# A change to a kernel

A Trainium2 kernel in Tile. Each change is traced through the code before it is run; then its result is given, and at the end why.

## The inputs

From the reference program:

~~~python
kernel_name = 'mk_gnn_preln_d2_gnn_r16_6fbc54'
~~~

The reference program's inputs, by name, type and shape:

~~~text
x: float32 [6250, 64]
src: int32 [200000]
dst: int32 [200000]
edge_attr_16: float32 [200000, 16]
L0_gnn_Wl1: float32 [64, 64]
L0_gnn_Wr1: float32 [64, 64]
L0_gnn_a1: float32 [4, 16]
L0_gnn_b1: float32 [64]
L0_gnn_Wl2: float32 [64, 64]
L0_gnn_Wr2: float32 [64, 64]
L0_gnn_a2: float32 [4, 16]
L0_gnn_b2: float32 [64]
L0_gnn_Wl3: float32 [64, 64]
L0_gnn_Wr3: float32 [64, 64]
L0_gnn_a3: float32 [4, 16]
L0_gnn_b3: float32 [64]
L1_gnn_W_edge: float32 [64, 16]
L1_gnn_b_edge: float32 [64]
L1_gnn_W1: float32 [64, 64]
L1_gnn_b1: float32 [64]
L1_gnn_gamma: float32 [64]
L1_gnn_beta: float32 [64]
L1_gnn_W2: float32 [64, 64]
L1_gnn_b2: float32 [64]
~~~

## The kernel

This version passes the check below. Parts that the changes do not touch are left out, as marked.

~~~python
import math
from contextlib import ExitStack
import concourse.bass as bass
import concourse.tile as tile
from concourse import mybir
from concourse.masks import make_identity
F32 = mybir.dt.float32
BF = mybir.dt.bfloat16
F8 = mybir.dt.float8e4
I32 = mybir.dt.int32
U32 = mybir.dt.uint32
AF = mybir.ActivationFunctionType
ALU = mybir.AluOpType
AX = mybir.AxisListType
ET = mybir.EngineType
P = 128
N = 6250
E = 200000
C = 64
H = 4
O = 16
DE = 16
NB = (N + P - 1) // P
# ... lines 24 to 28 left out
T = 34
WB = 2
# ... lines 31 to 34 left out
QC = [30, 18, 16, 15, 15, 14, 14, 13, 13, 12, 12, 12, 12, 11, 11, 11, 11, 10, 10, 10, 10, 10, 9,
      9, 9, 9, 9, 8, 8, 8, 8, 8, 7, 7, 7, 7, 7, 6, 6, 6, 6, 6, 5, 5, 5, 4, 4, 3, 3]
QX = max(QC)
QM = max(QC[1:])
W = C + H
RW = 3 * W
SX = T + QX
QO = 4
LO = QO + QX
CO = LO + T // 2
R2 = CO + SX // 2 + 1
KB = 15
PG_N = 7
NPG = (T + PG_N - 1) // PG_N
def degree_caps():
# ... lines 50 to 59 left out
    for b in range(NB):
        for k in range(159):
            mu = N * over[k]
            sd = math.sqrt(mu * (1.0 - over[k]))
            if mu < 2e-3 or (b > 0 and mu + 5.0 * sd <= b * P):
                caps.append(k)
                break
    return caps
CAPS = degree_caps()
DMX = max(CAPS)
GROUPS = [(0, 5), (5, 14), (14, 24), (24, 36), (36, NB)]
# ... lines 71 to 82 stand in the diff
for _b in range(NB):
    QOFF.append(QOFF[-1] + QC[_b])
QTOT = QOFF[-1]
def gnn_kernel(tc, a, out, dbg=None):
    with ExitStack() as ctx:
        _gnn(ctx, tc, tc.nc, a, out, dbg)
def _gnn(ctx, tc, nc, a, out, dbg):
    def pool(name, bufs, **kw):
        return ctx.enter_context(tc.tile_pool(name=name, bufs=bufs, **kw))
    PS = bass.MemoryType.PSUM
    dram = pool("dram", 1, space=bass.MemoryType.DRAM)
# ... lines 94 to 99 left out
    def scatter(table, idx, i, group):
        s = nc.gpsimd.indirect_dma_start(
            out=table, out_offset=bass.IndirectOffsetOnAxis(ap=idx, axis=0),
            in_=i, in_offset=None,
        )
        s = getattr(s, "ins", s)
        tc.declare_no_dep(s, group=group, reason="disjoint rows")
        tc.add_to_no_dep_group(group, s)
    tabs = [dram.tile([NP, RW], F32, name=f"tab{l}") for l in range(4)]
    tabv = [t.rearrange("n (k c) -> (n k) c", k=3) for t in tabs]
    xxr = dram.tile([NP, C + W], F32, name="xxr")
    rec_d = dram.tile([NP, 4], I32, name="rec_d")
    cod_d = [dram.tile([P, T + QC[b]], BF, name=f"cod_d{b}") for b in range(NB)]
    ea_d = dram.tile([NB, P, P // 2 * 3 * DE], BF, name="ea_d")
    y1_d = dram.tile([C, NP], F32, name="y1_d")
    h_d = dram.tile([NB, P, C], F32, name="h_d")
    x2_d = dram.tile([NB, P, C], F32, name="x2_d")
    rec2_d = dram.tile([NP, R2], I32, name="rec2_d")
    loc_d = dram.tile([NB, T, P], BF, name="loc_d")
# ... lines 119 to 125 stand in the diff
    nc.vector.tensor_copy(identb, ident)
    epsc = const.tile([P, 1], F32, name="epsc")
    nc.gpsimd.memset(epsc, 1e-5)
    bbc = const.tile([P, 3, C], F32, name="bbc")
    for l in range(3):
        nc.scalar.dma_start(bbc[:, l, :], a[f"L0_gnn_b{l + 1}"].partition_broadcast(P))
    bebc = const.tile([P, C], F32, name="bebc")
    b2bc = const.tile([P, C], F32, name="b2bc")
    nc.scalar.dma_start(bebc, a["L1_gnn_b_edge"].partition_broadcast(P))
    nc.scalar.dma_start(b2bc, a["L1_gnn_b2"].partition_broadcast(P))
    colp = const.tile([C, 5], F32, name="colp")
    for i, n in enumerate(("L1_gnn_b1", "L1_gnn_gamma", "L1_gnn_beta", "L0_gnn_b1", "L0_gnn_b2")):
# ... lines 138 to 143 left out
    rexp = const.tile([T, 2, P], BF, name="rexp")
    ip = const.tile([P, WB], F32, name="ip")
    recS = const.tile([P, NB, 4], I32, name="recS")
    degs = const.tile([P, NB], F32, name="degs")
    rec2 = const.tile([P, NB, 4], I32, name="rec2")
    rptr = const.tile([P, NB], I32, name="rptr")
    wedge = const.tile([6 * DE, C], BF, name="wedge")
# ... lines 151 to 153 left out
    padm = const.tile([P, 1], F32, name="padm")
    padr = const.tile([P, W], F32, name="padr")
    def layer_norm_relu(pl, xin, o, nb, nm):
        st = pl.tile([P, nb, 4], F32, tag="ln_st", name=f"st{nm}")
        sq = pl.tile([P, nb, C], F32, tag="ln_sq", name=f"sq{nm}")
        nc.vector.tensor_reduce(st[:, :, 0], xin, AX.X, ALU.add)
        nc.vector.tensor_scalar(st[:, :, 0], st[:, :, 0], 1.0 / C, None, ALU.mult)
        nc.vector.tensor_tensor(o, xin, st[:, :, 0:1].to_broadcast([P, nb, C]), ALU.subtract)
        nc.vector.tensor_tensor(sq, o, o, ALU.mult)
        nc.vector.tensor_reduce(st[:, :, 1], sq, AX.X, ALU.add)
        nc.scalar.activation(st[:, :, 2], st[:, :, 1], AF.Sqrt, bias=epsc, scale=1.0 / C)
        nc.vector.reciprocal(st[:, :, 3], st[:, :, 2])
        nc.vector.scalar_tensor_tensor(
            o, o, 0.0, st[:, :, 3:4].to_broadcast([P, nb, C]), ALU.max, ALU.mult
        )
    def split(ro, src_ps, tmp):
        rb = ro[:, W:W + 3 * W // 2].bitcast(BF).rearrange("p (s c) -> p s c", s=3)
        nc.scalar.copy(rb[:, 0, :], src_ps)
        nc.scalar.copy(ro[:, 0:W], src_ps)
        nc.vector.tensor_tensor(tmp, ro[:, 0:W], rb[:, 0, :], ALU.subtract)
        nc.scalar.copy(rb[:, 1, :], tmp)
        nc.vector.tensor_tensor(rb[:, 2, :], tmp, rb[:, 1, :], ALU.subtract)
    with ExitStack() as sx:
        sp = sx.enter_context(tc.tile_pool(name="sp", bufs=1))
        sw = sx.enter_context(tc.tile_pool(name="sw", bufs=2))
        pp = sx.enter_context(tc.tile_pool(name="pp", bufs=2, space=PS))
        pk = sx.enter_context(tc.tile_pool(name="pk", bufs=1, space=PS))
        ax = ExitStack()
        sa = ax.enter_context(tc.tile_pool(name="sa", bufs=1))
        saw = ax.enter_context(tc.tile_pool(name="saw", bufs=2))
# ... lines 184 to 201 left out
        iob = sp.tile([P, P], BF, name="iob")
        iof = sp.tile([P, P], F32, name="iof")
        lt = sp.tile([P, P], BF, name="lt")
# ... lines 205 to 227 left out
        nc.vector.tensor_scalar(hd, hd, float(O - 1), None, ALU.is_le)
# ... lines 229 to 350 left out
        def ranks(val, nm, rkp):
            v = sp.tile([P, NB], F32, name=f"rv{nm}")
            nc.vector.tensor_scalar(v, val, float(P - 1), None, ALU.min)
            oh = rkp.tile([P, NB, P], BF, tag="rk_oh", name=f"rk_oh{nm}")
# ... lines 355 to 404 left out
        if True:
# ... lines 406 to 410 left out
            tv = tabs[0].rearrange("(p b) c -> p b c", p=P)
            for b in range(NB):
# ... lines 413 to 416 left out
                po = pt[:, 256:256 + 2 * W]
# ... lines 418 to 453 left out
        for gi, (b0, b1) in enumerate(GROUPS):
            D = -(-CAPS[b0] // 8) * 8
# ... lines 456 to 556 left out
            nc.vector.tensor_scalar(
                picks[:, b0:b1, :], y, (1 << KB) - 1, None, ALU.bitwise_and
# ... lines 559 to 562 left out
        nc.vector.tensor_reduce(L, has_, AX.X, ALU.add)
        nc.vector.tensor_tensor(L, degs, L, ALU.subtract)
# ... lines 565 to 572 left out
        codes = recb[:, :, CO:CO + SX // 2].bitcast(BF)
        at = sb.tile([P, NB, T], I32, name="at")
        nc.vector.tensor_scalar(at, picks, P - 1, None, ALU.bitwise_and)
        nc.vector.tensor_scalar(codes[:, :, 0:T], at, -1.0, None, ALU.add)
        li = sb.tile([P, NB, QX], I32, name="li")
        nc.vector.tensor_copy(li, lv[:, :, 0:QX])
        nc.vector.tensor_scalar(at[:, :, 0:QX], li, P - 1, None, ALU.bitwise_and)
        nc.vector.tensor_scalar(codes[:, :, T:SX], at[:, :, 0:QX], -1.0, None, ALU.add)
        lz = sb.tile([P, NB, QX], I32, name="lz")
        nc.vector.tensor_scalar(lz, li, 0.0, float(N + P), ALU.is_equal, ALU.mult)
        nc.vector.tensor_scalar(li, li, 7, None, ALU.logical_shift_right)
        nc.vector.scalar_tensor_tensor(li, li, -float(P), lz, ALU.add, ALU.add)
        rows(recb[:, :, QO:QO + QX], li, 3.0, sb, [P, NB, QX], "li")
# ... lines 586 to 595 left out
        nc.vector.tensor_tensor(
            picks, picks, wp[:, None, :].to_broadcast([P, NB, T]), ALU.bitwise_xor
        )
        nc.vector.tensor_scalar(picks, picks, 7, None, ALU.logical_shift_right)
        nc.vector.tensor_tensor(recb[:, :, LO:CO].bitcast(BF), picks, none, ALU.add)
        for b in range(NB):
            scatter(rec2_d, rr2[:, b:b + 1], recb[:, b, :], "rec2")
        rs = sb.tile([P, NB, R2], I32, name="rs")
        nc.sync.dma_start(rs, rec2_d.rearrange("(p b) f -> p b f", p=P))
        nc.vector.tensor_copy(rec2, rs[:, :, 0:4])
        nc.vector.tensor_copy(rptr, rs[:, :, R2 - 1])
        for b in range(NB):
            nc.scalar.dma_start(
                cod_d[b], rs[:, b, CO:CO + SX // 2].bitcast(BF)[:, 0:T + QC[b]]
# ... lines 610 to 612 left out
        for b0 in range(0, NB, 8):
            nb = min(8, NB - b0)
            pl_ = pp.tile([T, 8, P], BF, tag="pt", name=f"plo{b0}")
            for b in range(nb):
                nc.tensor.transpose(
                    pl_[:, b, :], rs[:, b0 + b, LO:CO].bitcast(BF), identb
                )
            lo_s = sw.tile([T, 8, P], BF, tag="lo_s", name=f"lo_s{b0}")
            nc.scalar.copy(lo_s[:, :nb, :], pl_[:, :nb, :])
            ms_s = sw.tile([T, 8, P], BF, tag="ms_s", name=f"ms_s{b0}")
# ... lines 623 to 625 left out
            nc.sync.dma_start(loc_d[b0:b0 + nb].rearrange("b t n -> t b n"), lo_s[:, :nb, :])
            nc.sync.dma_start(msk_d[b0:b0 + nb].rearrange("b t n -> t b n"), ms_s[:, :nb, :])
        capr = sb.tile([1, 2, NB], F32, name="capr")
        for i, caps in enumerate((CAPS, QC)):
            b = 0
            while b < NB:
# ... lines 632 to 634 left out
                nc.gpsimd.memset(capr[:, i, b:e], float(caps[b]))
# ... lines 636 to 638 left out
        nc.vector.tensor_tensor(viol[:, 1, :], rec2[0:1, :, 2], capr[:, 1, :], ALU.is_gt)
        flag = sb.tile([1, 1], F32, name="flag")
        nc.vector.tensor_reduce(flag, viol, AX.XY, ALU.add)
        nc.vector.tensor_copy(flagi, flag)
        if dbg is not None:
            nc.sync.dma_start(dbg["rs"], rs)
            nc.sync.dma_start(dbg["recS"], recS)
            nc.sync.dma_start(dbg["flag"], flagi)
# ... lines 647 to 701 stand in the diff
                        ALU.is_equal,
                    )
            def keep_one_hot(i):
                nc.gpsimd.dma_start(
                    oh_d[ORDER[i]], st[i]["oh"].rearrange("p k t n -> p (k t n)")
                )
# ... lines 708 to 714 stand in the diff
                s, b = st[i], ORDER[i]
                for j in range(j0, min(j1, QC[b])):
                    gather(s["gq"][:, j, :], tabv[l], qidx[:, QOFF[b] + j:QOFF[b] + j + 1])
            def own(i):
                s, b = st[i], ORDER[i]
                xg = s["xg"] = wk.tile([P, C + W], F32, tag="xg", name=f"xg{l}_{i}", bufs=5)
                gather(xg, xxr.rearrange("n (k c) -> (n k) c", k=3), rec2[:, b, 1:2])
                nc.sync.dma_start(x_d[b], xg[:, 0:C])
            def pgather(i, k_):
                s = st[i]
                if k_ == 0:
                    s["g"] = gp.tile([P, T, W], F32, tag="g", name=f"g{l}_{i}", bufs=3)
                t0 = k_ * PG_N
                n = min(PG_N, T - t0)
                pp = s["pp"] = pg.tile([P, PG_N, W], F32, tag="pp", name=f"pp{l}_{i}_{k_}")
                for t in range(t0, t0 + n):
                    for k in range(WB):
                        for x in range(3):
                            nc.tensor.matmul(
                                pp[:, t - t0, :], s["oh"][:, k, t, :], tb[:, WL[t] + k, x, :],
                                start=(k == 0 and x == 0), stop=(k == WB - 1 and x == 2),
                            )
                nc.scalar.copy(s["g"][:, t0:t0 + n, :], pp[:, :n, :])
# ... lines 738 to 747 stand in the diff
                )
                nc.vector.tensor_tensor(
                    z[:, T:S, :], s["gq"][:, :q, 0:C], xr.to_broadcast([P, q, C]), ALU.add
                )
                s["lt"] = plt.tile([P, 3, P], F32, tag="lt", name=f"lt{l}_{i}")
                s["pw"] = {}
            def trans(i, gk):
                s, S = st[i], S_(i)
                s0 = gk * 8
                if s0 >= S:
                    return
                n = min(8, S - s0)
                zt = pz.tile([P, 4, P], F32, tag="zt", name=f"zt{l}_{i}_{gk}")
                for k in range((n + 1) // 2):
                    m = min(2, n - 2 * k)
                    nc.tensor.transpose(
                        zt[:m * C, k, :],
                        s["z"][:, s0 + 2 * k:s0 + 2 * k + m, :].rearrange("p s c -> p (s c)"),
                        ident,
                    )
                zr = s[f"zr{gk}"] = wk.tile(
                    [P, 4, P], F32, tag="zr", name=f"zr{l}_{i}_{gk}", bufs=3
                )
                full = n // 2
                if full:
                    nc.scalar.activation(zr[:, :full, :], zt[:, :full, :], AF.Relu)
                if n % 2:
                    nc.scalar.activation(zr[:C, full, :], zt[:C, full, :], AF.Relu)
            def logits(i, gk):
                s, S = st[i], S_(i)
                s0 = gk * 8
                if s0 >= S:
                    return
                n = min(8, S - s0)
                zr, x, j = s[f"zr{gk}"], gk // 4, gk % 4
                if j == 0:
                    w = s["pw"][x] = 32 * ((n + 1) // 2)
                    if x < 2:
                        nc.tensor.matmul(
                            s["lt"][:w, x, :], rexp[:, x, :w], s["mt"], start=True, stop=False
                        )
                for k in range((n + 1) // 2):
                    m = min(2, n - 2 * k)
                    s1 = s0 + 2 * k
                    nc.tensor.matmul(
                        s["lt"][32 * k:32 * k + 32, x, :], abj[:m * C, l, j, :], zr[:m * C, k, :],
                        start=(x == 2 and j == 0), stop=(j == 3 or s1 + 8 >= S),
                        tile_position=(0, 32 * k),
                    )
            def logits_out(i):
                s = st[i]
                lts = s["lts"] = wk.tile([P, 3, P], F32, tag="lts", name=f"lts{l}_{i}", bufs=1)
                ns, nf = len(s["pw"]), sum(v == P for v in s["pw"].values())
                nc.scalar.copy(lts[:, :nf, :], s["lt"][:, :nf, :])
                if nf < ns:
                    w = s["pw"][nf]
                    nc.scalar.copy(lts[:w, nf, :], s["lt"][:w, nf, :])
            def logits_back(i):
                s = st[i]
                s["L"] = pl.tile([P, 3, P], F32, tag="L", name=f"L{l}_{i}")
                for x, w in s["pw"].items():
# ... lines 809 to 823 stand in the diff
                for x in s["pw"]:
                    n = min(32, S - 32 * x)
                    lv = s["L"][:, x, :].rearrange("p (k j c) -> p j k c", k=4, j=4)
                    ev = e[:, 32 * x:32 * x + n, :].rearrange("p s h -> p (s h)")
                    fj, r = n // 8, n % 8
                    parts = []
                    if fj:
                        parts.append((
                            ev[:, :32 * fj].rearrange("p (j k c) -> p j k c", k=4, c=8), lv[:, :fj]
                        ))
                    if r // 2:
                        parts.append((
# ... lines 836 to 840 left out
                    if r % 2:
                        o = 32 * fj + 8 * (r // 2)
                        parts.append((ev[:, o:o + H], lv[:, fj, r // 2, 0:H]))
                    for d, v in parts:
                        nc.vector.tensor_tensor(d, d, v, ALU.add)
                m = s["m"] = wk.tile([P, H], F32, tag="m", name=f"m{l}_{i}")
                nc.vector.tensor_reduce(
                    m, e[:, :S, :].rearrange("p s h -> p h s"), AX.X, ALU.max, negate=True
                )
            def expo(i):
                s, S = st[i], S_(i)
                e = s["e"]
                sm = s["sm"] = wk.tile([P, H], F32, tag="sm", name=f"sm{l}_{i}", bufs=3)
                for h in range(H):
                    nc.scalar.activation(
                        e[:, :S, h], e[:, :S, h], AF.Exp, bias=s["m"][:, h:h + 1], scale=1.0,
                        accum_out=sm[:, h:h + 1],
                    )
            def weigh(i):
                s, S = st[i], S_(i)
                for lo, hi, g in ((0, T, s["g"]), (T, S, s["gq"])):
                    nc.vector.tensor_tensor(
                        s["z"][:, lo:hi, :].rearrange("p s (h o) -> p s h o", h=H),
                        g[:, :hi - lo, 0:C].rearrange("p s (h o) -> p s h o", h=H),
                        s["e"][:, lo:hi, :, None].to_broadcast([P, hi - lo, H, O]), ALU.mult,
                    )
            def total(i):
                s, S = st[i], S_(i)
                s["U"] = wk.tile([P, C], F32, tag="U", name=f"U{l}_{i}")
                nc.vector.tensor_reduce(
                    s["U"], s["z"][:, :S, :].rearrange("p s c -> p c s"), AX.X, ALU.add
                )
            def denom(i, k):
                s = st[i]
                if k == 0:
                    s["qd"] = wk.tile([P, H], F32, tag="qd", name=f"qd{l}_{i}")
# ... lines 877 to 879 left out
            def divide(i):
                s = st[i]
                o = s["o"] = wk.tile([P, C], F32, tag="o", name=f"o{l}_{i}")
                nc.vector.tensor_tensor(
                    o.rearrange("p (h c) -> p h c", h=H),
                    s["U"].rearrange("p (h c) -> p h c", h=H),
                    s["qd"][:, :, None].to_broadcast([P, H, O]), ALU.mult,
                )
            def fin_t(i):
                s = st[i]
                f = s["f"] = pf.tile([P, 512], F32, tag="f", name=f"f{l}_{i}")
                nc.tensor.transpose(f[:C, :P], s["o"], ident)
                s["ht"] = wk.tile([C, P], F32, tag="ht", name=f"ht{l}_{i}")
# ... lines 893 to 900 left out
            def fin_c(i):
                s, b = st[i], ORDER[i]
                po = s["f"][:, 256:256 + 2 * W]
                ro = s["ro"] = ros[i % 3]
                if b == NB - 1:
                    nc.vector.scalar_tensor_tensor(
                        po[:, 0:W], po[:, 0:W], padm, padr, ALU.mult, ALU.add
                    )
                rb = s["rb"] = ro[:, W:W + 3 * W // 2].bitcast(BF).rearrange(
                    "p (s c) -> p s c", s=3
# ... lines 911 to 918 stand in the diff
                s["r1"] = wk.tile([P, W], F32, tag="r1", name=f"r1{l}_{i}")
                nc.vector.tensor_tensor(s["r1"], s["ro"][:, 0:W], s["rb"][:, 0, :], ALU.subtract)
                nc.scalar.copy(s["rb"][:, 1, :], s["r1"])
            def fin_e(i):
                s = st[i]
# ... lines 924 to 966 stand in the diff
            lead = 4
            bigat = ORDER.index(0)
            bigfrom = 8
            bigq = 0
            def pool_work(i):
                nonlocal bigq
                if i < NB and i != bigat:
                    left_tile(i)
                    left(i, 0, QM)
                if i == bigfrom:
                    left_tile(bigat)
                if bigfrom <= i <= bigat:
                    upto = -(-QX * (i - bigfrom + 1) // (bigat - bigfrom + 1))
                    left(bigat, bigq, upto)
# ... lines 981 to 1001 stand in the diff
                for i in range(NB + 4):
                    A, B = i + 2, i + 1
                    if i + 3 < NB:
                        load(i + 3)
                    if i + lead < NB:
                        pool_work(i + lead)
                    if l < 2:
# ... lines 1009 to 1019 stand in the diff
                    do(expo, i)
                    do(pgather, A, 2)
                    do(denom, i - 1, 0)
# ... lines 1023 to 1031 stand in the diff
                    do(trans, B, 2)
                    do(trans, B, 3)
                    do(pgather, A, 3)
# ... lines 1035 to 1042 stand in the diff
                    do(trans, B, 5)
                    if l < 2:
                        do(fin_t, i - 1)
                    do(pgather, A, 4)
                    if l == 0:
                        do(keep_one_hot, A)
                    do(logits, B, 4)
                    do(logits, B, 5)
                    if l < 2:
                        do(fin_p, i - 1)
                    for k in range(6, ng):
                        do(trans, B, k)
                        do(logits, B, k)
# ... lines 1056 to 1061 stand in the diff
        pt = psum.tile([P, 512], F32, tag="pt", name=f"ptg{nm}{b}")
        nc.tensor.transpose(pt[:C, :P], o, ident)
        ht = wk.tile([C, P], F32, tag="ht", name=f"htg{nm}{b}")
        nc.scalar.copy(ht, pt[:C, :P])
        nc.tensor.matmul(pt[:C, 256:256 + P], w1t, ht, start=True, stop=True)
        nc.scalar.activation(
            y1[:, b * P:(b + 1) * P], pt[:C, 256:256 + P], AF.Identity, bias=colp[:, 0:1],
            scale=1.0,
        )
    def tail(wk, big, psum, y1, x2, ids, nm):
# ... lines 1072 to 1081 left out
        nc.vector.tensor_tensor(mv[:, 3:4], colp[:, 2:3], mv[:, 3:4], ALU.subtract)
        for b in range(NB):
# ... lines 1084 to 1087 left out
            po = psum.tile([P, 512], F32, tag="pt", name=f"pof{nm}{b}")
            nc.tensor.matmul(po[:, 0:C], r, w2t, start=True, stop=True)
            o = wk.tile([P, C], F32, tag="o", name=f"of{nm}{b}")
            nc.vector.tensor_tensor(o, po[:, 0:C], x2[:, b, :], ALU.add)
            nc.vector.tensor_tensor(o, o, b2bc, ALU.add)
            scatter(out, ids[:, b, :], o, f"out{nm}")
    srcv = a["src"].rearrange("(k s) -> k s", s=1)
    def src_rows(wk, sl, D, nm):
        hi = wk.tile([P, DMX], I32, tag="hi", name=f"hi{nm}")
        nc.vector.tensor_scalar(hi[:, :D], sl[:, :D], 7, None, ALU.logical_shift_right)
        nc.vector.tensor_scalar(sl[:, :D], sl[:, :D], P - 1, None, ALU.bitwise_and)
        nc.vector.scalar_tensor_tensor(
            sl[:, :D], sl[:, :D], float(NB), hi[:, :D], ALU.mult, ALU.add
        )
        nc.vector.tensor_scalar(sl[:, :D], sl[:, :D], 3.0, None, ALU.mult)
    def gine():
        hf = P // 2
        eav = a["edge_attr_16"]
        with ExitStack() as mx:
            def gpool(name, bufs, **kw):
                return mx.enter_context(tc.tile_pool(name=name, bufs=bufs, **kw))
            one = gpool("oneg", 1)
            gp = gpool("gpg", 2)
            wk = gpool("wkg2", 2)
            pg = gpool("pgg", 2, space=PS)
            pm = gpool("pmg", 3, space=PS)
            pl = gpool("plg", 2, space=PS)
            pf = gpool("pfg", 1, space=PS)
            tb = one.tile([P, NB, 3, C], BF, name="tb3")
            tbv = tabs[3].rearrange("(p b) c -> p b c", p=P)
            for b0 in range(0, NB, 13):
                b1 = min(NB, b0 + 13)
                nc.sync.dma_start(
                    tb[:, b0:b1].rearrange("p b s c -> p b (s c)").bitcast(F32),
                    tbv[:, b0:b1, W:W + 3 * C // 2],
# ... lines 1123 to 1125 left out
            eats = [one.tile([P, TH, 6 * DE], BF, name=f"eat{k}") for k in range(4)]
            ohps = [one.tile([P, TH, 2, SX], BF, name=f"ohp{k}") for k in range(4)]
            for t in eats + ohps:
                nc.gpsimd.memset(t, 0.0)
            st = [dict() for _ in range(NB)]
            def S_(i):
                return T + QC[ORDER[i]]
            def D_(i):
                return min(hf, S_(i))
            def load(i):
                s, b = st[i], ORDER[i]
                s["oh"] = gp.tile([P, WB, T, P], F8, tag="oh", name=f"ohg{i}")
                nc.sync.dma_start(s["oh"].rearrange("p k t n -> p (k t n)"), oh_d[b])
                s["hh"] = wk.tile([P, C], F32, tag="hh", name=f"hh{i}")
                nc.sync.dma_start(s["hh"], h_d[b])
            def attrs(i):
                eg = st[i]["eg"] = gp.tile([P, hf, DE], F32, tag="eg", name=f"eg{i}", bufs=2)
                D = D_(i)
                gather(
                    eg[:, :D, :].rearrange("p d c -> p (d c)"), eav,
                    rptr[:, ORDER[i]:ORDER[i] + 1],
                )
            def attrs_split(i, k):
                s, D = st[i], D_(i)
                eg = s["eg"][:, :D, :]
                if k == 0:
                    s["es"] = gp.tile([P, hf, 3, DE], BF, tag="es", name=f"es{i}", bufs=1)
                es = s["es"][:, :D]
                if k == 0:
                    nc.scalar.copy(es[:, :, 0, :], eg)
                elif k == 1:
                    nc.vector.tensor_tensor(eg, eg, es[:, :, 0, :], ALU.subtract)
                    nc.vector.tensor_copy(es[:, :, 1, :], eg)
                else:
                    nc.vector.tensor_tensor(es[:, :, 2, :], eg, es[:, :, 1, :], ALU.subtract)
                    nc.sync.dma_start(
                        ea_d[ORDER[i], :, 0:3 * DE * D], es.rearrange("p d s c -> p (d s c)")
                    )
            def attrs_read(i, h):
                b, D, S = ORDER[i], D_(i), S_(i)
                e = eats[(NH * i + h) % len(eats)]
                ct = st[i]["ct", h] = gp.tile([P, TH, SX], BF, tag="ct", name=f"ct{i}_{h}", bufs=3)
# ... lines 1168 to 1177 left out
            def expand(i, h):
                S = S_(i)
# ... lines 1180 to 1191 left out
            def permute(i, h, k):
                s, S = st[i], S_(i)
# ... lines 1194 to 1207 left out
            def left(i):
                s, b = st[i], ORDER[i]
                q = QC[b]
                if b == 0:
                    s["gq"] = one.tile([P, QX, C], F32, name="gq0_3")
                else:
                    s["gq"] = gp.tile([P, QM, C], F32, tag="gq", name=f"gq3_{i}", bufs=3)
# ... lines 1215 to 1255 left out
                nc.vector.tensor_tensor(U[:, 0, :], U[:, 0, :], s["hh"], ALU.add)
# ... lines 1257 to 1272 left out
            def do(f, i, *x):
                if 0 <= i < NB:
                    f(i, *x)
# ... lines 1276 to 1303 left out
        with ExitStack() as mx:
            mp = mx.enter_context(tc.tile_pool(name="mp", bufs=1))
            wk = mx.enter_context(tc.tile_pool(name="wkt", bufs=4))
            psum = mx.enter_context(tc.tile_pool(name="psumt", bufs=4, space=PS))
            y1 = mp.tile([C, NP], F32, name="y1")
            x2 = mp.tile([P, NB, C], F32, name="x2")
# ... lines 1310 to 1319 left out
    def general_path():
        with ExitStack() as mx:
            mp = mx.enter_context(tc.tile_pool(name="gmp", bufs=1))
            wk = mx.enter_context(tc.tile_pool(name="wkg", bufs=1))
            psum = mx.enter_context(tc.tile_pool(name="psumg", bufs=2, space=PS))
# ... lines 1325 to 1339 left out
            xg = mp.tile([P, NB, C + W], F32, name="xgg")
# ... lines 1341 to 1355 left out
            S = mp.tile([P, H], F32, name="Sd")
            m = mp.tile([P, H], F32, name="md")
            for l in range(4):
                with tc.For_i(0, NB) as bi:
# ... lines 1360 to 1362 left out
                    if l < 3:
                        nc.vector.tensor_copy(xrb[:, None, :], xg[:, bass.ds(bi, 1), C:2 * C])
                        nc.vector.memset(S, 0.0)
                        nc.vector.memset(m, -BIG)
                    nd = nc.values_load(bmr[0:1, bass.ds(bi, 1)], min_val=1, max_val=E)
                    with tc.For_i(0, nd):
                        nc.vector.tensor_scalar(eposi, epos, float(E), None, ALU.min)
# ... lines 1370 to 1373 left out
                        gather(g, tabv[l], sl[:, 0:1])
                        z = wk.tile([P, C], F32, tag="z", name=f"zd{l}")
                        live = wk.tile([P, 1], F32, tag="live", name=f"lv{l}")
                        nc.vector.tensor_scalar(live, left_, 0.5, None, ALU.is_gt)
                        if l < 3:
# ... lines 1379 to 1382 left out
                            nc.vector.tensor_reduce(
                                e, z.rearrange("p (h o) -> p h o", h=H), AX.X, ALU.add
# ... lines 1385 to 1391 left out
                            nc.vector.tensor_tensor(mo[:, 0, :], m, mn, ALU.subtract)
                            nc.vector.tensor_tensor(mo[:, 1, :], e, mn, ALU.subtract)
                            nc.vector.tensor_copy(m, mn)
                            nc.scalar.activation(mo, mo, AF.Exp)
                            nc.vector.tensor_tensor(S, S, mo[:, 0, :], ALU.mult)
                            nc.vector.tensor_tensor(S, S, mo[:, 1, :], ALU.add)
                            u4 = U.rearrange("p (h o) -> p h o", h=H)
                            g4 = g.rearrange("p (h o) -> p h o", h=H)
                            nc.vector.tensor_tensor(
                                u4, u4, mo[:, 0, :, None].to_broadcast([P, H, O]), ALU.mult
                            )
                            nc.vector.tensor_tensor(
                                g4, g4, mo[:, 1, :, None].to_broadcast([P, H, O]), ALU.mult
                            )
                            nc.vector.tensor_tensor(U, U, g, ALU.add)
                        else:
# ... lines 1408 to 1412 left out
                            nc.scalar.copy(et, pt[:DE, :P])
# ... lines 1414 to 1420 left out
                        nc.vector.tensor_scalar(left_, left_, 1.0, None, ALU.subtract)
                    nc.vector.tensor_copy(uall[:, bass.ds(bi, 1), :], U[:, None, :])
                    if l < 3:
                        nc.vector.tensor_copy(sall[:, bass.ds(bi, 1), :], S[:, None, :])
# ... lines 1425 to 1428 left out
                nc.vector.tensor_tensor(
                    sall, sall, has[:, :, None].to_broadcast([P, NB, H]), ALU.mult
                )
                for b in range(NB):
                    o = wk.tile([P, C], F32, tag="o", name=f"og{l}_{b}")
                    nc.vector.tensor_tensor(
                        o.rearrange("p (h c) -> p h c", h=H),
                        uall[:, b, :].rearrange("p (h c) -> p h c", h=H),
                        sall[:, b, :, None].to_broadcast([P, H, O]), ALU.mult,
                    )
                    nc.vector.tensor_tensor(o, o, bbc[:, l, :], ALU.add)
                    ro = wk.tile([P, RW], F32, tag="ro", name=f"rog{l}_{b}", bufs=2)
                    nc.gpsimd.memset(ro, 0.0)
                    if l < 2:
                        nc.vector.tensor_scalar(o, o, 0.0, None, ALU.max)
                        pt = psum.tile([P, 512], F32, tag="pt", name=f"ptg{l}_{b}")
                        nc.tensor.transpose(pt[:C, :P], o, ident)
                        ht = wk.tile([C, P], F32, tag="ht", name=f"htd{l}_{b}")
                        nc.scalar.copy(ht, pt[:C, :P])
                        po = pt[:, 256:256 + 2 * W]
                        nc.tensor.matmul(po, ht, wide[:, l + 1, :], start=True, stop=True)
                        nc.scalar.copy(ro[:, 0:W], po[:, 0:W])
                        nc.scalar.copy(xg[:, b, C:], po[:, W:])
                    else:
                        nc.vector.tensor_tensor(xg[:, b, 0:C], xg[:, b, 0:C], o, ALU.add)
                        layer_norm_relu(
                            wk, xg[:, b:b + 1, 0:C], xg[:, b:b + 1, C:2 * C], 1, f"g{b}"
                        )
                        nc.vector.tensor_tensor(ro[:, 0:C], xg[:, b, C:2 * C], bebc, ALU.add)
                    scatter(tabv[l + 1], recS[:, b, 3:4], ro, f"g{l + 1}")
            y1 = mp.tile([C, NP], F32, name="y1g")
            for b in range(NB):
                finish_gine(wk, psum, b, uall[:, b, :], xg[:, b, C:2 * C], y1, "g")
# ... lines 1462 to 1469 stand in the diff
_INS = [
    "x", "src", "dst", "edge_attr_16",
    "L0_gnn_Wl1", "L0_gnn_Wr1", "L0_gnn_a1", "L0_gnn_b1",
    "L0_gnn_Wl2", "L0_gnn_Wr2", "L0_gnn_a2", "L0_gnn_b2",
    "L0_gnn_Wl3", "L0_gnn_Wr3", "L0_gnn_a3", "L0_gnn_b3",
    "L1_gnn_W_edge", "L1_gnn_b_edge", "L1_gnn_W1", "L1_gnn_b1",
    "L1_gnn_gamma", "L1_gnn_beta", "L1_gnn_W2", "L1_gnn_b2",
# ... lines 1477 to 1504 left out
~~~

## The check

Each version is built for the chip and then run in the instruction-level simulator with its race detector on. The run must end, and the outputs must be finite and agree with the reference within bounds. A version can fail by a data race, a semaphore race, a deadlock, NaN or inf, wrong values, a read of memory that it has not written, or a refusal by the build. The simulator fills memory that was never written with NaN and refuses most reads of bytes that still belong to an earlier tile. Tile gives a tile its slot at its first write; tiles of one tag take their slots in the order in which the code first writes them, while other ready work may be reordered; a deadlock over slots is found when the kernel is built. The race detector takes semaphore waits and drains, with what follows from them, as order. Queue order serves between TensorE's matmuls and transposes, except in the row-tile case below; on another engine it does not order a compute instruction's write after an earlier compute instruction's read, whatever the distance. It also counts as data races, when nothing orders them, two engines on one PSUM bank and 32-partition quadrant, reads included; two matmuls from different row tiles of one tiling mode into one bank and quadrant; and two Pool instructions in which different Q7 cores both read or both write the same 16 partitions, the cores being counted from each operand's start partition. A wait on an engine's compute instruction covers its earlier compute instructions. Most reads of SBUF or PSUM bytes last written under another tensor's name are refused, padding included.

## Change 1, to the kernel above

~~~diff
--- before.py
+++ after.py
@@ -71,12 +71,12 @@
 OFFS = [0]
 for _c in CAPS:
     OFFS.append(OFFS[-1] + _c)
-ORDER = []
-_rest = list(range(1, NB))
+ORDER = [NB - 1, NB - 2, NB - 3]
+_rest = list(range(1, NB - 3))
 while _rest:
-    ORDER.append(_rest.pop())
+    ORDER.append(_rest.pop(0))
     if _rest:
-        ORDER.append(_rest.pop(0))
+        ORDER.append(_rest.pop())
 BIGPOS = 40
 ORDER.insert(BIGPOS, 0)
 QOFF = [0]
@@ -119,7 +119,7 @@
     msk_d = dram.tile([NB, T, P], BF, name="msk_d")
     oh_d = dram.tile([NB, P, WB * T * P], F8, name="oh_d")
     x_d = dram.tile([NB, P, C], F32, name="x_d")
-    xr_d = [dram.tile([NB, P, W], F32, name=f"xr_d{l}") for l in range(3)]
+    xr_d = [dram.tile([NB, P, C], F32, name=f"xr_d{l}") for l in range(3)]
     ident = const.tile([P, P], F32, name="ident")
     make_identity(nc, ident)
     identb = const.tile([P, P], BF, name="identb")
@@ -647,55 +647,56 @@
             nc.sync.dma_start(dbg["lv"], lv)
     if dbg is not None:
         return
-    def gat_layer(l):
+    def gat_pools(lx):
+        def lpool(name, bufs, **kw):
+            return lx.enter_context(tc.tile_pool(name=name, bufs=bufs, **kw))
+        q = dict(
+            one=lpool("one", 1), gp=lpool("gp", 2), wk=lpool("wk", 2), pg=lpool("pg", 2, space=PS),
+            pz=lpool("pz", 3, space=PS), plt=lpool("plt", 1, space=PS),
+            pl=lpool("pl", 1, space=PS), pf=lpool("pf", 1, space=PS), ros=[],
+        )
+        for k in range(3):
+            r = q["one"].tile([P, RW], F32, name=f"ros{k}")
+            nc.gpsimd.memset(r, 0.0)
+            q["ros"].append(r)
+        return q
+    def gat_layer(l, pools):
         with ExitStack() as lx:
-            def lpool(name, bufs, **kw):
-                return lx.enter_context(tc.tile_pool(name=f"{name}{l}", bufs=bufs, **kw))
-            one = lpool("one", 1)
-            gp = lpool("gp", 2)
-            wk = lpool("wk", 2)
-            pg = lpool("pg", 2, space=PS)
-            pz = lpool("pz", 3, space=PS)
-            plt = lpool("plt", 1, space=PS)
-            pl = lpool("pl", 1, space=PS)
-            pf = lpool("pf", 1, space=PS)
-            tb = one.tile([P, NB, 3, W], BF, name=f"tb{l}")
+            lo_p = lx.enter_context(tc.tile_pool(name=f"own{l}", bufs=1))
+            one, gp, wk, pg, pz, plt, pl, pf, ros = (
+                pools[n] for n in ("one", "gp", "wk", "pg", "pz", "plt", "pl", "pf", "ros")
+            )
             tbv = tabs[l].rearrange("(p b) c -> p b c", p=P)
-            for b0 in range(0, NB, 13):
-                b1 = min(NB, b0 + 13)
-                nc.sync.dma_start(
-                    tb[:, b0:b1].rearrange("p b s c -> p b (s c)").bitcast(F32),
-                    tbv[:, b0:b1, W:W + 3 * W // 2],
-                )
-            ros = []
-            if l < 2:
-                for k in range(3):
-                    r = one.tile([P, RW], F32, name=f"ros{l}_{k}")
-                    nc.gpsimd.memset(r, 0.0)
-                    ros.append(r)
+            tb2 = one.tile([P, NB, 2 * P], BF, tag="tb", name=f"tb{l}")
+            tb = tb2[:, :, 0:3 * W].rearrange("p b (s c) -> p b s c", s=3)
+            def load_table():
+                for b0 in range(NB - 7, -1, -7):
+                    nc.sync.dma_start(
+                        tb2[:, b0:b0 + 7, :].bitcast(F32), tbv[:, b0:b0 + 7, W:W + P]
+                    )
             st = [dict() for _ in range(NB)]
             def S_(i):
                 return T + QC[ORDER[i]]
             def load(i):
                 s, b = st[i], ORDER[i]
                 if l == 0:
-                    s["lb"] = gp.tile([P, T * P], BF, tag="lb", name=f"lb{i}", bufs=1)
+                    s["lb"] = lo_p.tile([P, T * P], BF, tag="lb", name=f"lb{i}")
                     nc.sync.dma_start(
                         s["lb"], loc_d[b].rearrange("t n -> (t n)").partition_broadcast(P)
                     )
                 else:
-                    s["oh"] = gp.tile([P, WB, T, P], F8, tag="oh", name=f"oh{l}_{i}", bufs=3)
+                    s["oh"] = lo_p.tile([P, WB, T, P], F8, tag="oh", name=f"oh{l}_{i}", bufs=2)
                     nc.sync.dma_start(s["oh"].rearrange("p k t n -> p (k t n)"), oh_d[b])
                 s["mt"] = wk.tile([T, P], BF, tag="mt", name=f"mt{l}_{i}", bufs=4)
                 nc.sync.dma_start(s["mt"], msk_d[b])
                 if l > 0:
                     xg = s["xg"] = wk.tile([P, C + W], F32, tag="xg", name=f"xg{l}_{i}", bufs=5)
-                    nc.sync.dma_start(xg[:, C:], xr_d[l][b])
+                    nc.sync.dma_start(xg[:, C:2 * C], xr_d[l][b])
                     if l == 2:
                         nc.sync.dma_start(xg[:, 0:C], x_d[b])
             def one_hot(i):
                 s, b = st[i], ORDER[i]
-                oh = s["oh"] = gp.tile([P, WB, T, P], BF, tag="oh", name=f"oh{l}_{i}")
+                oh = s["oh"] = lo_p.tile([P, WB, T, P], BF, tag="oh", name=f"oh{l}_{i}", bufs=2)
                 for k in range(WB):
                     nc.vector.tensor_scalar(
                         oh[:, k].rearrange("p t n -> p (t n)"), s["lb"], ip[:, k:k + 1], None,
@@ -708,7 +709,7 @@
             def left_tile(i):
                 s, b = st[i], ORDER[i]
                 if b == 0:
-                    s["gq"] = one.tile([P, QX, W], F32, name=f"gq0_{l}")
+                    s["gq"] = one.tile([P, QX, W], F32, tag="gq0", name=f"gq0_{l}")
                 else:
                     s["gq"] = gp.tile([P, QM, W], F32, tag="gq", name=f"gq{l}_{i}", bufs=4)
             def left(i, j0, j1):
@@ -738,10 +739,7 @@
             def add_dst(i):
                 s, S = st[i], S_(i)
                 q = S - T
-                if q > QM:
-                    z = s["z"] = one.tile([P, S, C], F32, name=f"z0_{l}")
-                else:
-                    z = s["z"] = gp.tile([P, T + QM, C], F32, tag="z", name=f"z{l}_{i}", bufs=3)
+                z = s["z"] = gp.tile([P, SX, C], F32, tag="z", name=f"z{l}_{i}", bufs=3)
                 xr = s["xg"][:, None, C:2 * C]
                 nc.vector.tensor_tensor(
                     z[:, :T, :], s["g"][:, :, 0:C], xr.to_broadcast([P, T, C]), ALU.add
@@ -809,15 +807,9 @@
                     nc.tensor.transpose(s["L"][:, x, :w], s["lts"][:w, x, :], ident[:w, :w])
             def lin(i):
                 s, S = st[i], S_(i)
-                q = S - T
-                e = s["e"] = wk.tile([P, T + QX, H], F32, tag="e", name=f"e{l}_{i}")
-                ar = s["xg"][:, None, 2 * C:]
-                nc.vector.tensor_tensor(
-                    e[:, :T, :], s["g"][:, :, C:], ar.to_broadcast([P, T, H]), ALU.add
-                )
-                nc.vector.tensor_tensor(
-                    e[:, T:S, :], s["gq"][:, :q, C:], ar.to_broadcast([P, q, H]), ALU.add
-                )
+                e = s["e"] = wk.tile([P, SX, H], F32, tag="e", name=f"e{l}_{i}")
+                nc.scalar.copy(e[:, :T, :], s["g"][:, :, C:])
+                nc.scalar.copy(e[:, T:S, :], s["gq"][:, :S - T, C:])
             def top(i):
                 s, S = st[i], S_(i)
                 e = s["e"]
@@ -911,8 +903,8 @@
                 )
                 nc.scalar.copy(rb[:, 0, :], po[:, 0:W])
                 nc.scalar.copy(ro[:, 0:W], po[:, 0:W])
-                xn = wk.tile([P, W], F32, tag="xn", name=f"xn{l}_{i}")
-                nc.scalar.copy(xn, po[:, W:])
+                xn = wk.tile([P, C], F32, tag="xn", name=f"xn{l}_{i}")
+                nc.scalar.copy(xn, po[:, W:W + C])
                 nc.sync.dma_start(xr_d[l + 1][b], xn)
             def fin_d(i):
                 s = st[i]
@@ -924,43 +916,82 @@
                 nc.vector.tensor_tensor(s["rb"][:, 2, :], s["r1"], s["rb"][:, 1, :], ALU.subtract)
             def send(i):
                 scatter(tabv[l + 1], rec2[:, ORDER[i], 1:2], st[i]["ro"], f"tab{l + 1}")
-            CH = 7
-            chunk = {}
+            sizes = [6] * 7 + [4, 2, 1]
+            chunk_of = [(c, k) for c, n in enumerate(sizes) for k in range(n)]
+            chunk, pieces = {}, []
             def resid(i):
-                s, c = st[i], i // CH
-                if i % CH == 0:
-                    chunk[c] = gp.tile([P, CH, RW], F32, tag="ch", name=f"ch{c}")
-                    nc.gpsimd.memset(chunk[c], 0.0)
-                if i % CH == 0:
-                    s2 = chunk["x", c] = gp.tile([P, CH, 2, C], F32, tag="ch2", name=f"ch2{c}")
-                x2 = chunk["x", c][:, i % CH, 0, :]
+                s, (c, k) = st[i], chunk_of[i]
+                if k == 0:
+                    chunk[c] = (
+                        lo_p.tile([P, sizes[0], RW], F32, tag="ch", name=f"ch{c}", bufs=2),
+                        lo_p.tile([P, 2, sizes[0], C], F32, tag="ch2", name=f"ch2{c}", bufs=2),
+                    )
+                    nc.gpsimd.memset(chunk[c][0], 0.0)
+                x2 = chunk[c][1][:, 0, k, :]
                 nc.vector.tensor_tensor(x2, s["o"], bbc[:, l, :], ALU.add)
                 nc.vector.tensor_tensor(x2, x2, s["xg"][:, 0:C], ALU.add)
-                if i % CH == CH - 1:
-                    norm(c)
-            def norm(c):
-                t = chunk[c]
-                xh = chunk["x", c]
-                h = xh[:, :, 1, :]
-                layer_norm_relu(gp, xh[:, :, 0, :], h, CH, f"f{c}")
-                nc.vector.tensor_tensor(
-                    t[:, :, 0:C], h, bebc[:, None, :].to_broadcast([P, CH, C]), ALU.add
-                )
-                for k in range(CH):
-                    b = ORDER[c * CH + k]
-                    if b == NB - 1:
-                        nc.vector.tensor_scalar(t[:, k, 0:C], t[:, k, 0:C], padm, None, ALU.mult)
-                    nc.sync.dma_start(x2_d[b], xh[:, k, 0, :])
-                    nc.sync.dma_start(h_d[b], xh[:, k, 1, :])
-                tm = gp.tile([P, CH, C], F32, tag="ln_sq", name=f"tm{c}")
-                tv = t[:, :, W:W + 3 * C // 2].bitcast(BF).rearrange("p b (s c) -> p b s c", s=3)
-                nc.scalar.copy(tv[:, :, 0, :], t[:, :, 0:C])
-                nc.vector.tensor_tensor(tm, t[:, :, 0:C], tv[:, :, 0, :], ALU.subtract)
-                nc.scalar.copy(tv[:, :, 1, :], tm)
-                nc.vector.tensor_tensor(tv[:, :, 2, :], tm, tv[:, :, 1, :], ALU.subtract)
-            def send_chunk(c):
-                for k in range(CH):
-                    scatter(tabv[3], rec2[:, ORDER[c * CH + k], 1:2], chunk[c][:, k, :], "tab3")
+                if k == sizes[c] - 1:
+                    some(len(pieces))
+                    pieces.extend(norm(c, i - k))
+            def norm(c, i0):
+                n = sizes[c]
+                t, xh = chunk[c]
+                x2, h = xh[:, 0, 0:n, :], xh[:, 1, 0:n, :]
+                hb = t[:, 0:n, 0:C]
+                sq = lo_p.tile([P, sizes[0], C], F32, tag="sq", name=f"sq{c}")[:, 0:n, :]
+                v = lo_p.tile([P, 4, sizes[0]], F32, tag="nv", name=f"nv{c}", bufs=2)[:, :, 0:n]
+                sp_ = t[:, 0:n, W:W + 3 * C // 2].bitcast(BF).rearrange(
+                    "p b (s c) -> p b s c", s=3
+                )
+                V = nc.vector
+                def own_rows():
+                    for k in range(n):
+                        b = ORDER[i0 + k]
+                        if b == NB - 1:
+                            V.tensor_scalar(hb[:, k, :], hb[:, k, :], padm, None, ALU.mult)
+                        nc.sync.dma_start(x2_d[b], x2[:, k, :])
+                        nc.sync.dma_start(h_d[b], h[:, k, :])
+                def rows_out():
+                    for k in range(n):
+                        scatter(tabv[3], rec2[:, ORDER[i0 + k], 1:2], t[:, k, :], "tab3")
+                def wide_(u):
+                    return v[:, u, :, None].to_broadcast([P, n, C])
+                yield lambda: V.tensor_reduce(v[:, 0, :], x2, AX.X, ALU.add)
+                yield lambda: V.tensor_scalar(v[:, 0, :], v[:, 0, :], 1.0 / C, None, ALU.mult)
+                yield lambda: V.tensor_tensor(h, x2, wide_(0), ALU.subtract)
+                yield lambda: V.tensor_tensor(sq, h, h, ALU.mult)
+                yield lambda: V.tensor_reduce(v[:, 1, :], sq, AX.X, ALU.add)
+                yield lambda: V.tensor_scalar(
+                    v[:, 1, :], v[:, 1, :], 1.0 / C, 1e-5, ALU.mult, ALU.add
+                )
+                yield lambda: V.tensor_scalar(
+                    v[:, 2, :].bitcast(I32), v[:, 1, :].bitcast(I32), 1, None,
+                    ALU.logical_shift_right,
+                )
+                yield lambda: V.tensor_scalar(
+                    v[:, 2, :].bitcast(I32), v[:, 2, :].bitcast(I32), -1.0, float(0x5F3759DF),
+                    ALU.mult, ALU.add,
+                )
+                yield lambda: V.tensor_scalar(v[:, 1, :], v[:, 1, :], 0.5, None, ALU.mult)
+                for _ in range(4):
+                    yield lambda: V.tensor_tensor(v[:, 3, :], v[:, 2, :], v[:, 2, :], ALU.mult)
+                    yield lambda: V.tensor_tensor(v[:, 3, :], v[:, 3, :], v[:, 1, :], ALU.mult)
+                    yield lambda: V.scalar_tensor_tensor(
+                        v[:, 2, :], v[:, 3, :], 1.5, v[:, 2, :], ALU.subtract, ALU.mult
+                    )
+                yield lambda: V.scalar_tensor_tensor(h, h, 0.0, wide_(2), ALU.max, ALU.mult)
+                yield lambda: V.tensor_tensor(
+                    hb, h, bebc[:, None, :].to_broadcast([P, n, C]), ALU.add
+                )
+                yield own_rows
+                yield lambda: nc.scalar.copy(sp_[:, :, 0, :], hb)
+                yield lambda: V.tensor_tensor(sq, hb, sp_[:, :, 0, :], ALU.subtract)
+                yield lambda: nc.scalar.copy(sp_[:, :, 1, :], sq)
+                yield lambda: V.tensor_tensor(sp_[:, :, 2, :], sq, sp_[:, :, 1, :], ALU.subtract)
+                yield rows_out
+            def some(n):
+                for _ in range(min(n, len(pieces))):
+                    pieces.pop(0)()
             def do(f, i, *x):
                 if 0 <= i < NB:
                     f(i, *x)
@@ -981,21 +1012,27 @@
                     bigq = upto
                 if l == 0 and i < NB:
                     own(i)
+            ng = (SX + 7) // 8
             with tc.manual_schedule(engines={ET.PE, ET.DVE, ET.Activation}):
-                for i in range(3):
+                for i in range(2):
                     load(i)
-                    if l == 0 and i < 2:
+                    if l == 0:
                         one_hot(i)
+                load_table()
+                load(2)
                 for i in range(lead):
                     pool_work(i)
-                for i in range(2):
-                    for k in range(NPG):
-                        pgather(i, k)
-                    if l == 0:
-                        keep_one_hot(i)
+                for k in range(NPG):
+                    pgather(0, k)
                 add_dst(0)
-                ng = (T + QX + 7) // 8
-                for k in range(ng):
+                for k in range(NPG):
+                    pgather(1, k)
+                    trans(0, k)
+                    logits(0, k)
+                if l == 0:
+                    keep_one_hot(0)
+                    keep_one_hot(1)
+                for k in range(NPG, ng):
                     trans(0, k)
                     logits(0, k)
                 logits_out(0)
@@ -1009,11 +1046,12 @@
                         do(send, i - 3)
                     if l == 0:
                         do(one_hot, A)
+                    do(lin, i)
                     do(add_dst, B)
                     do(pgather, A, 0)
                     do(logits_back, i)
-                    do(lin, i)
                     do(top, i)
+                    some(2)
                     do(pgather, A, 1)
                     do(trans, B, 0)
                     do(trans, B, 1)
@@ -1023,9 +1061,11 @@
                     if l < 2:
                         do(fin_d, i - 2)
                     do(total, i - 1)
+                    some(1)
                     do(denom, i - 1, 1)
                     if l < 2:
                         do(fin_e, i - 2)
+                    some(1)
                     do(divide, i - 1)
                     do(logits, B, 0)
                     do(logits, B, 1)
@@ -1035,8 +1075,7 @@
                     do(weigh, i)
                     if l == 2:
                         do(resid, i - 1)
-                        if 0 <= i - 2 < NB and (i - 2) % CH == CH - 1:
-                            send_chunk((i - 2) // CH)
+                    some(2)
                     do(logits, B, 2)
                     do(logits, B, 3)
                     do(trans, B, 4)
@@ -1056,6 +1095,7 @@
                     do(logits_out, B)
                     if l < 2:
                         do(fin_c, i - 1)
+                some(len(pieces))
     def finish_gine(wk, psum, b, agg, hh, y1, nm):
         o = wk.tile([P, C], F32, tag="o", name=f"og{nm}{b}")
         nc.vector.tensor_tensor(o, agg, hh, ALU.add)
@@ -1462,8 +1502,10 @@
             tail(wk, mp, psum, y1, xg[:, :, 0:C], recS[:, :, 0:1], "g")
     over = nc.values_load(flagi, min_val=0, max_val=2 * NB)
     with tc.If(over < 1) as cmp:
-        for l in range(3):
-            gat_layer(l)
+        with ExitStack() as lx:
+            pools = gat_pools(lx)
+            for l in range(3):
+                gat_layer(l, pools)
         gine()
     with cmp.Else():
         general_path()
~~~

### Trace

1. Inventory, in diff order.
 - `ORDER`: starts 48, 47, 46, then alternates from both ends, with 0 at 40.
 - `xr_d`: rows shrink from W=68 to C=64.
 - `gat_pools`: shared SBUF/PSUM pools and three `ros`; `own{l}` holds `lb`, `oh`, `ch`, `ch2`, `sq`, `nv`.
 - `tb2`: [P,49,256] BF, loaded in seven DMAs.
 - `load`: `oh` goes to 2 buffers, and only C columns of xr are loaded.
 - `gq0` becomes a tag. `z` is always SX slots wide, 3 buffers.
 - `lin`: two ScalarE copies, no `ar` term. `xn`: C wide.
 - `resid`/`norm`: chunks of 6,…,4,2,1, with the normalisation cut into `pieces` and rsqrt by Newton.
 - Prologue and loop reordered; `some` calls added; the call site opens the pools once.

2. ORDER. `_rest` is 1..45, so 3+45=48 entries, and inserting 0 gives 49. Position 0 is still block 48, so the `padm` case meets `fin_c` first as before. `bigat`=40, and `bigfrom`=8 lies below it. At i=8 `upto` is ceil(30/33)=1; at i=40 it is 30. All 30 right slots are gathered before use. Coverage is complete.

3. Table load. `b0` runs 42,35,…,0, seven blocks each, covering 0..48. The destination bitcasts to 128 fp32 and the source is `W:W+P` = 68..195, inside RW=204. The view `0:3*W` is 204 BF of 256. Who writes columns 170..195, which were not read before? For layers 1 and 2, `ros` is memset over its full 204 columns, `fin_c`/`fin_e` write only 0..169, and `send` scatters the full `ro`. For layer 0 the rows are written in lines 418 to 453, which are left out. Those lines decide whether columns 170..195 of `tabs[0]` hold anything, and nothing printed shows them unwritten. This remains the open exposure.

4. Persistent `ros`. Layer 0 ends with i=48 on `ros[0]`; layer 1 starts at i=0 on `ros[0]`. The last send is issued at trip 51, inside NB+4=53. Tile tracks that write-after-read by tile accesses, and the padding columns stay zero because nothing writes them. The three names gave separate tiles before in one pool, so they do here.

5. Dropped `ar`. Is the result changed? `ar` is one value per destination and head, added to every slot's `e`. `top` takes the maximum over all S slots, `expo` subtracts it, and `denom` divides by the sum, so the constant cancels. Does anything printed still read `xg[:, 2C:]` in the fast path? `add_dst` takes `C:2*C` and `resid` takes `0:C`. The missing last four columns have no visible reader. `xn` gets `po[:, W:W+C]`, matching the DRAM row of 64.

6. `lin` on ScalarE. Shapes are [P,34,4] and [P,q,4], SBUF to SBUF fp32, legal. It is issued before `add_dst(B)`. `e(i)` takes the slot of `e(i-2)`, last read by `weigh(i-2)`, two trips back. `gq(i)` was started four trips back, and its slot needs `weigh(i-4)`. ScalarE therefore waits on nothing later in its own fixed order.

7. `z`. At trip i `add_dst(i+1)` needs the slot of z(i-2). `total(i-2)` ran in trip i-1. Live are i-1, i, i+1: three slots, three buffers. For block 0, S=64=SX fits. Readers stop at S.

8. `oh` with two buffers, layers 1 and 2. `load(2)` stands before `pgather(0)` and needs oh(0)'s slot. Does this close a cycle? The DMA queue is not among the manually scheduled engines, and `pgather(0)` needs oh(0), the table, PSUM slots and a `g` slot; none needs `load(2)`. `load_table` is written before it. In the loop `load(i+3)` needs oh(i+1), whose five gathers ended in trip i-1. In layer 0, `one_hot(2)` needs pgather(0) and keep_one_hot(0), both in the prologue; `lb` with one buffer frees after `one_hot(1)` before load(2). No cycle.

9. Prologue. S_(0)=34+3=37. `trans`/`logits` run k=0..4; k=4 gives s0=32, n=5, width 96, and its stop condition 32+8>=37 holds. k=5 gives s0=40 and returns. Each `zr` is consumed straight after its write. The `lt` bank is drained by `logits_out(0)` before `logits(1)` in trip 0. PSUM banks: 2+3+1+1+1=8, exactly the eight available.

10. Chunks. 7·6+4+2+1=49. `norm` yields 9+12+2+6=29 pieces. A trip runs 2+1+1+2=6, so six trips cover 29. Chunk 8 (2 rows) gets fewer trips, but `some(len(pieces))` flushes before extending. When chunk c+2 memsets its `ch` slot, chunk c's scatters were already issued at the end of chunk c+1. `sq` has one buffer, and its earlier user is flushed too. The closures belong to one generator call each, so `n`, `t`, `v` are not rebound. The final `some(len(pieces))` empties the one-row chunk.

11. Rsqrt arithmetic. `v1 = sumsq/64 + 1e-5`; the shift is on int32 views, exact by the Trainium skill's page on DVE raw-bit mode. The next op, magic minus x, runs in fp32 and rounds above 2^24, an error of some tens in the integer, harmless as a seed. The result near 1e9 fits int32. Each Newton trip computes (0.5·v·y² − 1.5)·y, which is the negative of the usual step. Does the sign survive? Four trips flip it four times, so it ends positive. `v1` is halved after the seed is taken. Then max(h,0)·rstd equals relu of the norm.

12. Piece order. `own_rows` masks `hb` by `padm` before the splits and stores unmasked h, as the old `norm` did. `rows_out` comes last. Columns 64..67 and 164..203 come from the memset. `x2` at `[:, 0, k, :]` and `h` at `[:, 1]` are disjoint. Every row read in 0:n was written by `resid`.

13. Space, layer 0. tb +5096, z0 −16384, z +3·3072=9216: net −2072, with `xn` smaller too. Layer 2's own pool is 17408+9792+6144+1536+192=35072, below layer 0's 8704+34816=43520. Shared tags are all already present in layer 0. The peak shrinks.

14. Weighing. No cycle, stale read or numerical fault follows from the printed lines. The riskiest new access is the wider table read `tbv[:, b0:b0 + 7, W:W + P]`. It is closed for layers 1 and 2 by `nc.gpsimd.memset(r, 0.0)` with the full-row scatter in `send`; layer 0 rests on left-out lines. If it failed, it would be as a read of unwritten memory. The forecast is a pass.

Verdict before the run: it passes the check (chance of passing: 77 in 100).

### Result

The version passed the check.

## Why change 1 passed

A near version deadlocked:

~~~text
DeadlockException: Deadlock detected!
Tile hh2_58777 (needed by I-58778, InstDMACopy from kernel.py::1179) is waiting for a slot of tag 'hh' of pool 'wkg2' (bufs=2); all of that tag's slots are held by hh0_58194, hh1_58336.
Tile ch9_57946 (needed by I-57948, InstMemset from kernel.py::929) is waiting for a slot of tag 'ch' of pool 'own2' (bufs=2); all of that tag's slots are held by ch7_56686, ch8_57862.
Tile ch29_57947 (needed by I-57949, InstTensorTensor from kernel.py::931) is waiting for a slot of tag 'ch2' of pool 'own2' (bufs=2); all of that tag's slots are held by ch27_56687, ch28_57863.
[cut]
~~~

From that version to this one:

~~~diff
--- before.py
+++ after.py
@@ -932,4 +932,5 @@
                 nc.vector.tensor_tensor(x2, x2, s["xg"][:, 0:C], ALU.add)
                 if k == sizes[c] - 1:
+                    some(len(pieces))
                     pieces.extend(norm(c, i - k))
             def norm(c, i0):
~~~

The place that could most easily have broken is the end of layer 2, where `sizes` shrinks to 4, 2, 1 while `norm` still makes 29 pieces per chunk and a trip runs only six. `ch` and `ch2` have two buffers, so chunk 9 needs chunk 7's slots.

Without `some(len(pieces))`, five pieces of chunk 6 are still queued when chunk 7's 29 are appended. By the `resid(48)` call in trip 49, only 13 of chunk 7's pieces have been issued. The other 16, with `rows_out`, come later in code order. DVE order is fixed by `tc.manual_schedule`, so the add that first writes `ch29` stands ahead of the DVE pieces that must finish with `ch27`. The message names exactly this: `ch9` waits on `ch7`, `ch8`, and `ch29` on `ch27`, `ch28`. The `hh` line is likely downstream, since that tile belongs to the later `gine` stage.

With the line, `resid(47)` issues all of chunk 7's remaining pieces before chunk 8's are appended, so both old tiles can be released before chunk 9's first write. The deciding rule comes from the check and the message: a slot frees only after its old tile's accesses, and these may not stand behind the waiting write in a fixed order.

The trace in hindsight. Step 10 decided it: chunk c's scatters "were already issued at the end of chunk c+1". Its recount holds: 9+12+2+6=29 pieces, 2+1+1+2=6 per trip, 7·6+4+2+1=49 rows. It named the flush but did not follow the short tail to the 16 pieces that would otherwise remain.

Step 3 left `tabs[0]` columns 170 to 195 to left-out lines; the pass settles that the simulator refused no such read. Step 5 relied partly on left-out lines of `denom`; the pass agrees with its cancellation. Step 13's sums recount correctly: +5096−16384+9216=−2072, and 35072 against 43520. Behaviour on a chip: not run.

To carry over. When work on a rotating tile with two buffers is cut into deferred pieces in a fixed engine order, count the pieces issued before the tile two chunks later is first written, at the shortest chunks as well as the regular ones. Check that a flush stands before that write.
